# A change to a kernel

A Trainium2 kernel in raw Bass. Each change is traced through the code before it is run; then its result is given, and at the end why.

## The inputs

From the reference program:

~~~python
kernel_name = 'mk_early_fusion_d1_tok_img512_r4_073b1d'
~~~

The reference program's inputs, by name, type and shape:

~~~text
x: float32 [16, 3, 176, 208]
txt: float32 [16, 128, 128]
L0_tok_W: float32 [128, 768]
L0_tok_b: float32 [128]
L0_tok_cls_token: float32 [1, 1, 128]
L0_tok_pos_emb: float32 [1, 144, 1]
L0_attn_in_w: float32 [512, 128]
L0_attn_in_b: float32 [512]
L0_attn_conv_w: float32 [256, 1, 4]
L0_attn_conv_b: float32 [256]
L0_attn_xp_w: float32 [288, 256]
L0_attn_xp_b: float32 [288]
L0_attn_dt_w: float32 [256, 256]
L0_attn_dt_b: float32 [256]
L0_attn_A_log: float32 [256, 16]
L0_attn_D_skip: float32 [256]
L0_attn_out_w: float32 [128, 256]
L0_attn_out_b: float32 [128]
L0_attn_ln_g: float32 [128]
L0_attn_ln_b: float32 [128]
L0_ffn_Wr: float32 [128, 8]
L0_ffn_W1: float32 [8, 128, 512]
L0_ffn_b1: float32 [8, 512]
L0_ffn_W2: float32 [8, 512, 128]
L0_ffn_b2: float32 [8, 128]
~~~

## The kernel

This version passes the check below. Parts that the changes do not touch are left out, as marked.

~~~python
from contextlib import ExitStack
import concourse.bass as bass
from concourse import mybir
ALU = mybir.AluOpType
ACT = mybir.ActivationFunctionType
AX = mybir.AxisListType
F32 = mybir.dt.float32
BF16 = mybir.dt.bfloat16
I32 = mybir.dt.int32
P = 128
B = 16
NPATCH = 143
TI = NPATCH + 1
T = TI + 128
KT = 6
NH = 2
NS = 16
KC = 4
# ... lines 19 to 34 stand in the diff
    with eng.Fori(1, B // 2) as i:
        for s in range(2):
            body(i * 2 + s, s, False)
def skewed(eng, head, tail):
    head(0, 0, True)
    head(1, 1, True)
    tail(0, 0, True)
    head(2, 0, False)
    tail(1, 1, True)
    with eng.Fori(1, B // 2 - 1) as i:
        for s in range(2):
            head(i * 2 + s + 1, 1 - s, False)
            tail(i * 2 + s, s, False)
    head(B - 1, 1, False)
    tail(B - 2, 0, False)
    tail(B - 1, 1, False)
# ... lines 51 to 58 stand in the diff
        def sem(name):
            return ctx.enter_context(nc.semaphore(name))
        bank = [ctx.enter_context(nc.psum_tensor(f"bank{i}", [P, 512], F32)) for i in range(8)]
        WORK = 10952
        work = sb("work", [P, WORK])
        xn = sb("xn", [P, B, T])
        xs = sb("xs", [P, B, NH, T])
        dt = sb("dt", [P, B, NH, T])
        dtx = sb("dtx", [P, B, NH, T])
        bc = sb("bc", [96, B, T], BF16)
        vec = sb("vec", [P, NV])
        hvec = sb("hvec", [P, NV])
        ident = sb("ident", [P, P])
        sel = sb("sel", [96, 32, P], BF16)
# ... lines 73 to 82 left out
        def view(arr, off, *shape, rows=P, dtype=F32):
            size = 1
            for d in shape:
                size *= d
            v = arr[0:rows, off:off + (size if dtype != BF16 else size // 2)]
            if dtype != F32:
                v = v.bitcast(dtype)
            names = "abcd"[:len(shape)]
            return v if len(shape) == 1 else v.rearrange(
                f"p ({' '.join(names)}) -> p {' '.join(names)}", **dict(zip(names, shape)))
        hT = view(work, 0, B, T)
        oT = dt[:, :, :, :].rearrange("p b h t -> p (b h t)")[:, 0:B * T].rearrange("p (b t) -> p b t", b=B)
        class Scratch:
            def __init__(self, off=B * T):
                self.off = off
            def take(self, *shape, **kw):
                size = 1
                for d in shape:
                    size *= d
                v = view(work, self.off, *shape, **kw)
                self.off += size if kw.get("dtype") != BF16 else size // 2
                assert self.off <= WORK, self.off
                return v
            def two(self, *shape, **kw):
                return [self.take(*shape, **kw) for _ in range(2)]
# ... lines 108 to 111 left out
        stage_done = [sem(f"stage{k}_done") for k in range(9)]
        def fence(eng, k):
            eng.drain().then_inc(stage_done[k], 1)
            eng.wait_ge(stage_done[k], 4)
        passed = sem("passed")
        def apart(eng):
            eng.sem_inc(passed, 1)
        block = ctx.enter_context(nc.Block())
        consts_in, late_in, text_in, tok_mm, tok_ev = (
            sem(n) for n in ("consts_in", "late_in", "text_in", "tok_mm", "tok_ev"))
        pat_in = [sem(f"pat_in{s}") for s in range(2)]
# ... lines 123 to 131 left out
        def tok_sync(sp):
            for dst, src in EARLY:
                sp.dma_start(dst, src).then_inc(consts_in, 16)
# ... lines 135 to 143 left out
        def tok_pe(pe):
            pe.wait_ge(consts_in, 16 * len(EARLY))
            def tok(b, s, first):
# ... lines 147 to 150 left out
                for k in range(KT):
                    mm = nc.tensor.matmul(bank[s][:, 0:TI], tokw_s[:, k, :], pat[s][:, k, :], start=False,
# ... lines 153 to 155 left out
        def tok_act(act):
            def evict(b, s, first):
                act.wait_ge(tok_mm, b + 1)
                nc.scalar.copy(row(hT, b)[:, 0:TI], bank[s][:, 0:TI]).then_inc(tok_ev, 1)
# ... lines 160 to 163 left out
        class LayerNorm:
# ... lines 165 to 181 left out
            def act(self, act):
# ... lines 183 to 188 left out
                def rstd(b, s, first):
                    act.wait_ge(self.var, b + 1)
                    nc.scalar.activation(ln_log[s], bank[2 + s][:, 0:T], ACT.Ln,
                                         bias=vec[:, V_EPS:V_EPS + 1]).then_inc(self.log, 1)
# ... lines 193 to 227 left out
        def conv_pe(pe):
            pe.wait_ge(setup_ok, SETUP)
            def inproj(b, s, first):
                if not first:
                    pe.wait_ge(in_ev, b - 1)
                for h in range(NH):
                    mm = nc.tensor.matmul(bank[4 * s + h][:, 0:T], inw_s[:, h * P:(h + 1) * P], row(xn, b),
                                          start=True, stop=True)
                mm.then_inc(in_mm, 1)
            def conv(b, s, first):
# ... lines 238 to 240 left out
                for h in range(NH):
                    for k in range(KC):
                        mm = nc.tensor.matmul(bank[4 * s + 2 + h][:, 0:T], diag[:, h, k, :],
# ... lines 244 to 246 left out
        def conv_act(act):
# ... lines 248 to 250 left out
            def evict(b, s, first):
                act.wait_ge(in_mm, b + 1)
                if not first:
                    act.wait_ge(conv_mm, b - 1)
                for h in range(NH):
                    a = nc.scalar.activation(xpad[s][:, h, KC - 1:], bank[4 * s + h][:, 0:T], ACT.Identity,
                                             bias=vec[:, V_INB + h:V_INB + h + 1])
                a.then_inc(in_ev, 1)
            def gate(b, s, first):
# ... lines 260 to 262 left out
                for h in range(NH):
                    a = nc.scalar.activation(cth[s][:, h, :], bank[4 * s + 2 + h][:, 0:T], ACT.Tanh, scale=0.5,
                                             bias=hvec[:, V_CB + h:V_CB + h + 1])
                a.then_inc(conv_th, 1)
                for h in range(NH):
                    a = nc.scalar.activation(chalf[s][:, h, :], bank[4 * s + 2 + h][:, 0:T], ACT.Identity, scale=0.5,
                                             bias=hvec[:, V_CB + h:V_CB + h + 1])
# ... lines 270 to 312 left out
            def evict(b, s, first):
                act.wait_ge(xp_mm, b + 1)
                if not first:
                    act.wait_ge(dt_mm, b - 1)
                for h in range(NH):
                    a = nc.scalar.activation(dtin[s][:, h, :], bank[3 * s + 1 + h][:, 0:T], ACT.Identity,
                                             bias=vec[:, V_DTIN + h:V_DTIN + h + 1])
                a.then_inc(dtin_ev, 1)
                if not first:
                    act.wait_ge(bc_sub, 2 * b - 2)
                nc.scalar.activation(bcf[s], bank[3 * s][0:32, 0:T], ACT.Identity, bias=xpb_s[:, :]).then_inc(bcf_ev, 1)
# ... lines 324 to 389 left out
        S = {n: sem(f"scan_{n}") for n in ("bmm", "cmm", "ccopy", "clip", "logsum", "logtail", "decay", "gate", "src",
# ... lines 391 to 475 left out
        def scan_act(act):
            scan_starts(act, "act")
            act.wait_ge(h_saved, 16)
            def head(x):
                until(act, "clip", x.k)
                until(act, "state", x.k - 2)
                nc.scalar.activation(x.body(s_a[x.s]), x.body(s_u), ACT.Exp).then_inc(S["decay"], 1)
                until(act, "logtail" if x.carries else "logsum", x.k)
                nc.scalar.activation(x.flat(s_L[x.s]), x.flat(s_L[x.s]), ACT.Tanh, scale=0.5,
                                     bias=vec[:, V_LE:V_LE + 1]).then_inc(S["gate"], 1)
                until(act, "cmm", x.k)
                until(act, "out", x.k - 2)
                nc.scalar.copy(s_c[x.s][:, 0:x.gb * x.tl], bank[2 + x.s][:, 0:x.gb * x.tl]).then_inc(S["ccopy"], 1)
            tiles(act, "act", nothing, head, nothing)
        def scan_dve(dve):
# ... lines 491 to 516 left out
            def head(x):
                until(dve, "decay", x.k - 1)
                until(dve, "logsum", x.k - 1)
                if x.carried:
                    nc.vector.tensor_scalar(x.seg(s_u)[:, :, 0:1], x.carry(carryL).rearrange(
                        "p (s o) -> p s o", o=1), 1.0, None, ALU.mult).then_inc(s_pads, 1)
                for h in range(NH):
                    a = nc.vector.tensor_scalar(x.body_bh(s_u)[:, :, h, :], x.array(dt)[:, :, h, :],
                                                negA[:, h, bass.ds(x.n, 1)], LOG_FLOOR, ALU.mult, ALU.max)
                a.then_inc(S["clip"], 1)
                until(dve, "clip", x.k)
                until(dve, "inp", x.k - 2)
                nc.vector.tensor_tensor_scan(x.flat(s_L[x.s]), x.flat(s_mask), x.flat(s_u), 0.0, ALU.mult,
                                             ALU.add).then_inc(S["logsum"], 1)
                if x.carries:
                    until(dve, "logsum", x.k)
                    nc.vector.tensor_scalar(x.carry(carryL), x.seg(s_L[x.s])[:, :, x.tl:].rearrange(
                        "p s o -> p (s o)"), 1.0, None, ALU.mult).then_inc(S["logtail"], 1)
            def tail(x):
# ... lines 536 to 555 left out
        def scan_pool(pool):
            scan_starts(pool, "pool")
            pool.wait_ge(s_yD, 1)
            def sum_up(x):
# ... lines 560 to 562 left out
                nc.gpsimd.tensor_tensor(x.body_bh(s_w[x.s]), x.body_bh(s_w[x.s]), x.per_token(s_c[x.s]),
                                        ALU.mult).then_inc(S["out"], 1)
# ... lines 565 to 567 left out
                nc.gpsimd.tensor_tensor(x.array(xs), x.array(xs), x.body_bh(s_w[x.s]), ALU.add).then_inc(S["added"], 1)
            tiles(pool, "pool", nothing, nothing, sum_up)
        z_mm, z_th, z_half, z_silu, yz_ok, o_mm, o_ok, h_back = (
            sem(n) for n in ("z_mm", "z_th", "z_half", "z_silu", "yz_ok", "o_mm", "o_ok", "h_back"))
        m = Scratch()
        zth, zhalf = m.two(NH, T), m.two(NH, T)
        def gate_pe(pe):
            def z(b, s, first):
                if not first:
                    pe.wait_ge(z_half, b - 1)
                for h in range(NH):
                    mm = nc.tensor.matmul(bank[2 * s + h][:, 0:T], inw_s[:, (NH + h) * P:(NH + h + 1) * P],
                                          row(xn, b), start=True, stop=True)
                mm.then_inc(z_mm, 1)
            def outproj(b, s, first):
# ... lines 583 to 585 left out
                for k in range(NH):
                    mm = nc.tensor.matmul(bank[4 + s][:, 0:T], outw_s[:, k, :], both(dtx, b)[:, k, :],
                                          start=(k == 0), stop=(k == NH - 1))
                mm.then_inc(o_mm, 1)
            skewed(pe, z, outproj)
        def gate_act(act):
            def one(b, s, first):
# ... lines 593 to 595 left out
                for h in range(NH):
                    a = nc.scalar.activation(zth[s][:, h, :], bank[2 * s + h][:, 0:T], ACT.Tanh, scale=0.5,
                                             bias=hvec[:, V_INB + NH + h:V_INB + NH + h + 1])
                a.then_inc(z_th, 1)
                for h in range(NH):
                    a = nc.scalar.activation(zhalf[s][:, h, :], bank[2 * s + h][:, 0:T], ACT.Identity, scale=0.5,
                                             bias=hvec[:, V_INB + NH + h:V_INB + NH + h + 1])
                a.then_inc(z_half, 1)
            each_batch(act, one)
        def gate_dve(dve):
            def silu(b, s, first):
                dve.wait_ge(z_th, b + 1)
                dve.wait_ge(z_half, b + 1)
                nc.vector.scalar_tensor_tensor(both(dtx, b), zth[s], 1.0, zhalf[s], ALU.add,
                                               ALU.mult).then_inc(z_silu, 1)
                dve.wait_ge(z_silu, b + 1)
                nc.vector.tensor_tensor(both(dtx, b), both(dtx, b), both(xs, b), ALU.mult).then_inc(yz_ok, 1)
            def residual(b, s, first):
                dve.wait_ge(o_mm, b + 1)
                nc.vector.scalar_tensor_tensor(row(oT, b), bank[4 + s][:, 0:T], vec[:, V_OUTB:V_OUTB + 1],
                                               row(xn, b), ALU.add, ALU.add).then_inc(o_ok, 1)
            skewed(dve, silu, residual)
        ln_blk = LayerNorm("ln_blk", oT, oT)
        aff_ok, h2_ok = sem("aff_ok"), sem("h2_ok")
        def block_dve(dve):
            def add(b, s, first):
                dve.wait_ge(ln_blk.out, b + 1)
                nc.vector.tensor_scalar(row(oT, b), row(oT, b), vec[:, V_LNG:V_LNG + 1], vec[:, V_LNB:V_LNB + 1],
                                        ALU.mult, ALU.add).then_inc(aff_ok, 1)
                dve.wait_ge(aff_ok, b + 1)
                nc.vector.tensor_tensor(row(hT, b), row(hT, b), row(oT, b), ALU.add).then_inc(h2_ok, 1)
            dve.wait_ge(h_back, 16)
            ln_blk.dve(dve, finish=add)
        ln_moe = LayerNorm("ln_moe", hT, xn)
# ... lines 630 to 652 stand in the diff
            return smi[:, c:c + 1]
        def logits_pe(pe):
            def one(b, s, first):
                if not first:
                    pe.wait_ge(lg_ev, b - 1)
                nc.tensor.matmul(bank[s][0:E, 0:T], wr_s[:, :], row(xn, b), start=True, stop=True).then_inc(lg_mm, 1)
            each_batch(pe, one)
        def logits_act(act):
            def one(b, s, first):
                act.wait_ge(lg_mm, b + 1)
                nc.scalar.copy(row(lg, b), bank[s][0:E, 0:T]).then_inc(lg_ev, 1)
            each_batch(act, one)
        def route_sync(sp):
# ... lines 666 to 677 stand in the diff
                pe.wait_ge(rt_dve, ve)
                if ac:
# ... lines 680 to 706 stand in the diff
            dve.wait_ge(rt_pe, 1)
            did(nc.vector.tensor_reduce(rowe, bank[4][0:1, 0:P].rearrange("p (e b) -> p e b", e=E), AX.X,
                                        ALU.max))
            did(nc.vector.tensor_copy(rowx.rearrange("p (e b) -> p e b", e=E),
                                      rowe.rearrange("p (e o) -> p e o", o=1).to_broadcast([1, E, B])))
            dve.wait_ge(rt_pe, 2)
            did(nc.vector.tensor_scalar(col(C_NEG), bank[5][:, 0:1], -1.0, None, ALU.mult))
            dve.wait_ge(rt_pe, 3)
            did(nc.vector.reciprocal(col(C_INV), bank[6][:, 0:1]))
            did(nc.vector.tensor_scalar(prob, prob, col(C_INV), None, ALU.mult))
            did(nc.vector.memset(coli(C_THR), 0))
            assert n[0] == R_BITS
            with dve.Fori(0, NBITS) as i:
                nc.vector.tensor_tensor(coli(C_CAND), coli(C_THR), bitI[:, bass.ds(i, 1)],
                                        ALU.bitwise_or).then_inc(rt_cand, 1)
                dve.wait_ge(rt_cand, i + 1)
                nc.vector.tensor_scalar(flag, prob, col(C_CAND), None, ALU.is_ge, ALU.add,
                                        accum_out=col(C_CNT)).then_inc(rt_dve, 1)
                dve.wait_ge(rt_pe, i + 4)
                nc.vector.tensor_scalar(coli(C_ADD), bank[7][:, 0:1], float(CAP), bitF[:, bass.ds(i, 1)], ALU.is_ge,
                                        ALU.mult).then_inc(rt_dve, 1)
                dve.wait_ge(rt_dve, i * 3 + (R_BITS + 2))
                nc.vector.tensor_tensor(coli(C_THR), coli(C_THR), coli(C_ADD), ALU.bitwise_or).then_inc(rt_dve, 1)
                dve.wait_ge(rt_dve, i * 3 + (R_BITS + 3))
            n[0] += 3 * NBITS
            did(nc.vector.tensor_scalar(flag, prob, col(C_THR), None, ALU.is_gt))
            did(nc.vector.tensor_reduce(col(C_GT), flag, AX.X, ALU.add))
            did(nc.vector.tensor_scalar(lgr, prob, col(C_THR), None, ALU.is_equal))
            did(nc.vector.tensor_reduce(col(C_EQ), lgr, AX.X, ALU.add))
            did(nc.vector.tensor_tensor_scan(pick, ones_t, lgr, 0.0, ALU.mult, ALU.add))
            dve.wait_ge(rt_pe, 3 + NBITS + 2)
            did(nc.vector.tensor_scalar(pick, pick, bank[5][:, 0:1], bank[4][:, 0:1], ALU.add, ALU.add))
# ... lines 739 to 835 stand in the diff
            sp.wait_ge(stage_done[1], 4)
# ... lines 837 to 849 stand in the diff
                stage(pe)
# ... lines 851 to 857 stand in the diff
            for k, stage in enumerate((tok_act, ln_in.act, conv_act, steps_act, scan_act, gate_act, ln_blk.act,
                                       ln_moe.act)):
                stage(act)
# ... lines 861 to 867 stand in the diff
            for k, stage in enumerate((nothing, ln_in.dve, lambda e: (conv_setup_dve(e), conv_dve(e)), steps_dve,
                                       scan_dve, gate_dve, block_dve, ln_moe.dve)):
# ... lines 870 to 883 stand in the diff
           L0_ffn_b2):
    import ml_dtypes
    import numpy as np
    import concourse.bacc as bacc
    from concourse.bass_utils import run_bass_kernel_spmd
    f32 = np.float32
    def cols(v):
        return np.asarray(v).reshape(-1, P).T
    def halves(w):
        w = np.asarray(w)
# ... lines 894 to 897 left out
    patches = np.pad(patches, ((0, 0), (0, 0), (0, 0), (1, 0)))
    tok_cols = np.zeros((3, TI), f32)
    tok_cols[0] = np.asarray(L0_tok_pos_emb).reshape(-1)
    tok_cols[1, 0] = 1
    tok_cols[2, 1:] = 1
    xpb = np.asarray(L0_attn_xp_b)
    sel = np.zeros((3, 32, 32, P), f32)
    for j in range(32):
        sel[:, j, j] = 0.5 if j < NS else 1
# ... lines 907 to 912 stand in the diff
        "tokw": halves(np.asarray(L0_tok_W).T),
        "tok_rows": np.stack([np.ones(P, f32), np.asarray(L0_tok_cls_token).reshape(-1), np.asarray(L0_tok_b)]),
        "tok_cols": tok_cols,
# ... lines 916 to 922 stand in the diff
        "xpb": xpb[:2 * NS].reshape(-1, 1),
        "dtw": halves(np.asarray(L0_attn_dt_w).T),
        "alog": halves(L0_attn_A_log),
        "outw": halves(np.asarray(L0_attn_out_w).T),
# ... lines 927 to 937 stand in the diff
    nc = bacc.Bacc("TRN2", target_bir_lowering=False, num_devices=1)
    ins, aps = {}, {}
# ... lines 940 to 946 stand in the diff
~~~

## The check

Each version is built for the chip and then run in the instruction-level simulator with its race detector on. The run must end, and the outputs must be finite and agree with the reference within bounds. A version can fail by a data race, a semaphore race, a deadlock, NaN or inf, wrong values, a read of memory that it has not written, or a refusal by the build. The simulator fills memory that was never written with NaN and refuses most reads of bytes that still belong to an earlier tile. The race detector takes semaphore waits and drains, with what follows from them, as order. Queue order serves between TensorE's matmuls and transposes, except in the row-tile case below; on another engine it does not order a compute instruction's write after an earlier compute instruction's read, whatever the distance. It also counts as data races, when nothing orders them, two engines on one PSUM bank and 32-partition quadrant, reads included; two matmuls from different row tiles of one tiling mode into one bank and quadrant; and two Pool instructions in which different Q7 cores both read or both write the same 16 partitions, the cores being counted from each operand's start partition. A wait on an engine's compute instruction covers its earlier compute instructions. Most reads of SBUF or PSUM bytes last written under another tensor's name are refused, padding included.

## Change 1, to the kernel above

~~~diff
--- before.py
+++ after.py
@@ -19,16 +19,20 @@
 E = 8
 FT = 4
 CAP = 1024
-CHUNK = 512
+UNIT = 512
+UNITS = E * CAP // UNIT
+TPU = UNIT // P
+NG = B * T // UNIT
+SETS = 6
 LOG_FLOOR = -13.815510557964274
 LOG_EPS_HALF = 9.210340371976184
 SERIES_BELOW = 1.0 / 128
+KB = -(-T // P)
 NBITS = 30
 S_GONE = -104.0
 RANGES = [(0, 16, 16), (16, 48, 8), (64, T - 64, 2)]
 V_INB, V_CB, V_DTIN, V_DTB, V_D, V_OUTB, V_LNG, V_LNB, V_EPS, V_LE, V_B1 = 0, 4, 6, 8, 10, 12, 13, 14, 15, 16, 17
-V_B2 = V_B1 + E * FT
-NV = V_B2 + E
+NV = V_B1 + E * FT
 def each_batch(eng, body):
     body(0, 0, True)
     body(1, 1, True)
@@ -51,8 +55,9 @@
 def nothing(*_):
     pass
 def build_program(nc, patches, txt, tokw, tok_rows, tok_cols, vecs, inw, convw, xpw, xpb, dtw, alog, outw, wr,
-                  w1, w2, ident_c, sel_c, group_c, below_c, mean_c, bits_i, bits_f, out):
+                  w1, w2, b2, ident_c, sel_c, group_c, below_c, mean_c, bits_i, bits_f, iota_c, place_c, out):
     h_save = nc.dram_tensor("h_save", [P, B, T], F32, kind="Internal").ap()
+    x_rows = nc.dram_tensor("x_rows", [B * T, P], F32, kind="Internal").ap()
     with ExitStack() as ctx:
         def sb(name, shape, dt=F32):
             return ctx.enter_context(nc.sbuf_tensor(name, shape, dt))
@@ -630,23 +635,41 @@
         bigx = xs[:, :, :, :].rearrange("p b h t -> p (b h t)")
         bigd = dt[:, :, :, :].rearrange("p b h t -> p (b h t)")
         bigy = dtx[:, :, :, :].rearrange("p b h t -> p (b h t)")
-        lg_mm, lg_ev, lg_moved, rt_in, rt_pe, rt_dve, rt_act, rt_cand, wt_moved, w_in = (
-            sem(n) for n in ("lg_mm", "lg_ev", "lg_moved", "rt_in", "rt_pe", "rt_dve", "rt_act", "rt_cand", "wt_moved",
-                             "w_in"))
+        lg_mm, lg_ev, lg_moved, rt_in, rt_pe, rt_dve, rt_act, rt_cand, place_in, b2_in, w_in = (
+            sem(n) for n in ("lg_mm", "lg_ev", "lg_moved", "rt_in", "rt_pe", "rt_dve", "rt_act", "rt_cand",
+                             "place_in", "b2_in", "w_in"))
         lg = view(bigy, 0, B, T, rows=E)
-        wrow = view(bigy, 0, B * T, rows=32)
-        wq = view(bigy, B * T, B * T, rows=32, dtype=BF16)
-        wsp = bc[:, :, :].rearrange("p b t -> p (b t)")
         lgr = view(bigx, 0, T)
         prob, flag, pick, ones_t = (view(bigx, T * i, T) for i in (1, 2, 3, 4))
-        group, below = view(bigx, T * 5, P), view(bigx, T * 5 + P, P)
-        bitI, bitF = view(bigx, T * 5 + 2 * P, NBITS, dtype=I32), view(bigx, T * 5 + 2 * P + 32, NBITS)
-        sm = view(bigx, T * 5 + 2 * P + 64, 32)
+        slotI = view(bigx, T * 5, T, dtype=I32)
+        group, below = view(bigx, T * 6, P), view(bigx, T * 6 + P, P)
+        bitI, bitF = view(bigx, T * 6 + 2 * P, NBITS, dtype=I32), view(bigx, T * 6 + 2 * P + 32, NBITS)
+        sm = view(bigx, T * 6 + 2 * P + 64, 32)
         smi = sm.bitcast(I32)
-        rowv = view(bigx, T * 5 + 2 * P + 96, P, rows=1)
-        rowe = view(bigx, T * 5 + 3 * P + 96, E, rows=1)
-        rowx = view(bigx, T * 5 + 3 * P + 96 + E, P, rows=1)
-        C_MAX, C_NEG, C_SUM, C_INV, C_THR, C_CNT, C_ADD, C_CAND, C_GT, C_EQ, C_PRI, C_NEED = range(12)
+        rowe = view(bigx, T * 6 + 2 * P + 96, E, rows=1)
+        rowx = view(bigx, T * 6 + 2 * P + 96 + E, P, rows=1)
+        C_MAX, C_NEG, C_SUM, C_INV, C_THR, C_CNT, C_ADD, C_CAND, C_GT, C_EQ = range(10)
+        m = Scratch()
+        tin = {"x": m.take(UNIT), "h": m.take(UNIT)}
+        trow = {"x": m.take(TPU, P), "h": m.take(TPU, P)}
+        gath = [m.take(TPU, P), *trow.values()]
+        xe = m.two(UNIT)
+        place = m.take(E, KB * B, SETS, dtype=BF16)
+        tokT = {n: m.take(KB, P) for n in ("lo", "hi", "w")}
+        lowx = m.take(P, dtype=BF16)
+        hot_hi = m.take(KB * B, E, dtype=BF16)
+        found = m.take(P, rows=SETS * E)
+        chosen = m.take(2, CAP // P)
+        idx = m.take(E, CAP // P, dtype=I32)
+        hot_lo = [view(bigy, i * KB * B * P // 2, KB * B, P, dtype=BF16) for i in range(2)]
+        told = [view(bigy, KB * B * P + i * KB * B * SETS * 4, KB * B, SETS, 8, dtype=BF16) for i in range(2)]
+        hid = [view(bigx, 2600 + i * FT * UNIT, FT, UNIT) for i in range(2)]
+        oute = [view(bigx, 2600 + (2 * FT + i) * UNIT, TPU, P) for i in range(2)]
+        weight = view(bigx, 2600 + (2 * FT + 2) * UNIT, E, CAP // P)
+        b2_s = view(xn[:, :, :].rearrange("p b t -> p (b t)"), 0, E, P)
+        w1_s = view(bigd, 0, E, FT * P)
+        w2_s = view(bigd, E * FT * P, E, FT * P)
+        assert CAP // P == 8 and B * T % UNIT == 256
         def col(c):
             return sm[:, c:c + 1]
         def coli(c):
@@ -666,12 +689,48 @@
             sp.wait_ge(lg_ev, B)
             for e in range(E):
                 sp.dma_start(lgr[e * B:(e + 1) * B, :], lg[e:e + 1, :, :]).then_inc(lg_moved, 16)
-            sp.wait_ge(rt_dve, R_WEIGHTS)
-            for e in range(E):
-                sp.dma_start(wrow[NS + e:NS + e + 1, :].rearrange("e (b t) -> e b t", b=B),
-                             pick[e * B:(e + 1) * B, :]).then_inc(wt_moved, 16)
+        NGA = NG + 1
+        EARLY_G = 1
+        t_cp, t_mm, t_ev, t_st = ({n: sem(f"rows_{w}_{n}") for n in "xh"} for w in ("cp", "mm", "ev", "st"))
+        source = {"x": xn[:, :, :].rearrange("p b t -> p (b t)"), "h": work[:, 0:B * T]}
+        target = {"x": x_rows, "h": out}
+        def group_cp(pool, i, n=UNIT):
+            for a in "xh":
+                if not (isinstance(i, int) and i == 0):
+                    pool.wait_ge(t_mm[a], i)
+                    apart(pool)
+                nc.gpsimd.tensor_copy(tin[a][:, 0:n], source[a][:, bass.ds(i * UNIT, n)]).then_inc(t_cp[a], 1)
+        def group_mm(pe, a, i, n=UNIT):
+            pe.wait_ge(t_cp[a], i + 1)
+            if not (isinstance(i, int) and i == 0):
+                pe.wait_ge(t_ev[a], i)
+            bk = bank[2 if a == "x" else 3]
+            for j in range(n // P):
+                t = nc.tensor.transpose(bk[:, j * P:(j + 1) * P], tin[a][:, j * P:(j + 1) * P], ident[:, :])
+            t.then_inc(t_mm[a], 1)
+        def group_ev(act, i, n=UNIT):
+            for a in "xh":
+                act.wait_ge(t_mm[a], i + 1)
+                if not (isinstance(i, int) and i == 0):
+                    act.wait_ge(t_st[a], 16 * i)
+                bk = bank[2 if a == "x" else 3]
+                nc.scalar.copy(trow[a][:, 0:n // P, :], bk[:, 0:n].rearrange("p (j c) -> p j c", c=P)).then_inc(
+                    t_ev[a], 1)
+        def group_store(sp, i, n=UNIT):
+            for a in "xh":
+                sp.wait_ge(t_ev[a], i + 1)
+                sp.dma_start(target[a][bass.ds(i * UNIT, n), :].rearrange("(j p) c -> p j c", p=P),
+                             trow[a][:, 0:n // P, :]).then_inc(t_st[a], 16)
+        def rows_pool(pool):
+            with pool.Fori(0, NG) as i:
+                group_cp(pool, i)
+            group_cp(pool, NG, B * T - NG * UNIT)
+        def rows_sync(sp):
+            with sp.Fori(0, NG) as i:
+                group_store(sp, i)
+            group_store(sp, NG, B * T - NG * UNIT)
         R_BITS = 8
-        R_WEIGHTS = R_BITS + 3 * NBITS + 11
+        R_END = R_BITS + 3 * NBITS
         def route_pe(pe):
             n = [0]
             def mm(out_, lhsT, rhs, ve, ac=0):
@@ -680,27 +739,56 @@
                     pe.wait_ge(rt_act, ac)
                 n[0] += 1
                 nc.tensor.matmul(out_, lhsT, rhs, start=True, stop=True).then_inc(rt_pe, 1)
-            pe.wait_ge(rt_in, 16 * 4)
+            for i in range(EARLY_G):
+                for a in "xh":
+                    group_mm(pe, a, i)
+            pe.wait_ge(rt_in, 16 * 5)
             pe.wait_ge(rt_dve, 2)
             nc.tensor.transpose(bank[4][0:1, 0:P], col(C_MAX), ident[:, :]).then_inc(rt_pe, 1)
             mm(bank[5][:, 0:1], rowx[:, :], ident[0:1, 0:1], 4)
             mm(bank[6][:, 0:1], group, col(C_SUM), 5, 1)
-            with pe.Fori(0, NBITS) as i:
+            def bit(i):
                 pe.wait_ge(rt_dve, i * 3 + (R_BITS + 1))
                 nc.tensor.matmul(bank[7][:, 0:1], group, col(C_CNT), start=True, stop=True).then_inc(rt_pe, 1)
-            base = R_BITS + 3 * NBITS
-            mm(bank[4][:, 0:1], group, col(C_GT), base + 2)
-            mm(bank[5][:, 0:1], below, col(C_EQ), base + 4)
+            pairs = NG - EARLY_G
+            with pe.Fori(0, pairs) as i:
+                bit(i * 2)
+                group_mm(pe, "x", i + EARLY_G)
+                bit(i * 2 + 1)
+                group_mm(pe, "h", i + EARLY_G)
+            bit(pairs * 2)
+            group_mm(pe, "x", NG, B * T - NG * UNIT)
+            bit(pairs * 2 + 1)
+            group_mm(pe, "h", NG, B * T - NG * UNIT)
+            with pe.Fori(pairs * 2 + 2, NBITS) as i:
+                bit(i)
+            mm(bank[4][:, 0:1], group, col(C_GT), R_END + 2)
+            mm(bank[5][:, 0:1], below, col(C_EQ), R_END + 4)
+            mm(bank[6][:, 0:1], below, col(C_CNT), R_END + 10)
+            pe.wait_ge(t_ev["x"], NGA)
+            pe.wait_ge(t_ev["h"], NGA)
+            for j, (src, ve) in enumerate(((prob, R_END + 10), (pick, R_END + 15), (flag, R_END + 17))):
+                pe.wait_ge(rt_dve, ve)
+                for k in range(KB):
+                    w = min(P, T - k * P)
+                    t = nc.tensor.transpose(bank[j][0:w, k * P:(k + 1) * P], src[:, k * P:k * P + w], ident[:, :])
+                t.then_inc(rt_pe, 1)
+        RT_SLOTS = 3 + NBITS + 3
         def route_act(act):
+            for i in range(EARLY_G):
+                group_ev(act, i)
             act.wait_ge(rt_dve, 5)
             nc.scalar.activation(prob, lgr, ACT.Exp, bias=col(C_NEG), accum_out=col(C_SUM)).then_inc(rt_act, 1)
+            with act.Fori(EARLY_G, NG) as i:
+                group_ev(act, i)
+            group_ev(act, NG, B * T - NG * UNIT)
         def route_dve(dve):
             n = [0]
             def did(ins):
                 n[0] += 1
                 ins.then_inc(rt_dve, 1)
                 dve.wait_ge(rt_dve, n[0])
-            dve.wait_ge(rt_in, 16 * 4)
+            dve.wait_ge(rt_in, 16 * 5)
             did(nc.vector.memset(ones_t, 1.0))
             dve.wait_ge(lg_moved, 16 * E)
             did(nc.vector.tensor_reduce(col(C_MAX), lgr, AX.X, ALU.max))
@@ -739,97 +827,222 @@
             did(nc.vector.tensor_scalar(pick, pick, float(CAP), None, ALU.is_le))
             did(nc.vector.tensor_tensor(pick, pick, lgr, ALU.mult))
             did(nc.vector.tensor_tensor(pick, pick, flag, ALU.add))
-            did(nc.vector.tensor_tensor(pick, pick, prob, ALU.mult))
-            did(nc.vector.memset(wrow, 0.0))
-            assert n[0] == R_WEIGHTS
-            dve.wait_ge(wt_moved, 16 * E)
-            did(nc.vector.tensor_copy(wsp[0:32, :], wrow))
-            did(nc.vector.tensor_tensor(wrow, wrow, wsp[0:32, :], ALU.subtract))
-            did(nc.vector.tensor_copy(wq, wrow))
-            did(nc.vector.tensor_copy(wsp[32:64, :], wq))
-            did(nc.vector.tensor_tensor(wsp[64:96, :], wrow, wq, ALU.subtract))
-        hid = [view(bigx, 2600 + i * FT * CHUNK, FT, CHUNK) for i in range(2)]
-        w1_s = view(bigd, 0, E, FT * P)
-        w2_s = view(bigd, E * FT * P, E, FT * P)
-        part = [view(bigx, 2600 + 2 * FT * CHUNK + s * CHUNK, CHUNK) for s in range(2)]
-        M = {n: sem(f"moe_{n}") for n in ("hid", "gelu", "out", "wmm", "oev", "scaled", "added")}
-        stored = sem("stored")
-        hflat = work[:, 0:B * T]
-        xflat = xn[:, :, :].rearrange("p b t -> p (b t)")
-        def experts(eng, before, head, tail, after):
-            def chunk(c, n):
-                before(c, n)
-                head(c, n, 0, 0)
-                for e in range(E):
-                    if e + 1 < E:
-                        head(c, n, e + 1, (e + 1) % 2)
-                    tail(c, n, e, e % 2)
-                after(c, n)
-            with eng.Fori(0, B * T // CHUNK) as c:
-                chunk(c, CHUNK)
-            chunk(B * T // CHUNK, B * T % CHUNK)
-        def tokens(arr, c, n):
-            return arr[:, bass.ds(c * CHUNK, n)]
+            did(nc.vector.tensor_reduce(col(C_CNT), pick, AX.X, ALU.add))
+            did(nc.vector.tensor_tensor_scan(flag, ones_t, pick, 0.0, ALU.mult, ALU.add))
+            did(nc.vector.scalar_tensor_tensor(flag, pick, -2.0 * CAP, flag, ALU.mult, ALU.add))
+            dve.wait_ge(rt_pe, RT_SLOTS)
+            did(nc.vector.tensor_scalar(slotI, flag, bank[6][:, 0:1], 2.0 * CAP - 1, ALU.add, ALU.add))
+            did(nc.vector.tensor_scalar(lgr.bitcast(I32), slotI, P - 1, None, ALU.bitwise_and))
+            did(nc.vector.tensor_copy(pick, lgr.bitcast(I32)))
+            did(nc.vector.tensor_scalar(slotI, slotI, 7, None, ALU.logical_shift_right))
+            did(nc.vector.tensor_copy(flag, slotI))
+            assert n[0] == R_END + 17
+            for a in tokT.values():
+                did(nc.vector.memset(a[:, KB - 1, :], 0.0))
+            w = T - (KB - 1) * P
+            for j, a in enumerate((tokT["w"], tokT["lo"], tokT["hi"])):
+                dve.wait_ge(rt_pe, RT_SLOTS + 1 + j)
+                did(nc.vector.tensor_copy(a[:, 0:KB - 1, :], bank[j][:, 0:(KB - 1) * P].rearrange(
+                    "p (k c) -> p k c", c=P)))
+                did(nc.vector.tensor_copy(a[0:w, KB - 1, :], bank[j][0:w, (KB - 1) * P:KB * P]))
+            dve.wait_ge(place_in, 16)
+            wT = tokT["w"]
+            for i in range(3):
+                for k in range(KB):
+                    ins = nc.vector.tensor_copy(
+                        place[:, :, k * B:(k + 1) * B, 3 + i:4 + i].rearrange("p e b o -> p e (b o)"),
+                        wT[:, k, :].rearrange("p (e b) -> p e b", e=E))
+                did(ins)
+                if i < 2:
+                    for k in range(KB):
+                        part = place[:, :, k * B:(k + 1) * B, 3 + i:4 + i].rearrange("p e b o -> p e (b o)")
+                        ins = nc.vector.tensor_tensor(wT[:, k, :].rearrange("p (e b) -> p e b", e=E),
+                                                      wT[:, k, :].rearrange("p (e b) -> p e b", e=E), part,
+                                                      ALU.subtract)
+                    did(ins)
+        C = {n: sem(f"slot_{n}") for n in ("hi", "lo", "told", "mm", "cp", "tr", "sum", "idx")}
+        M = {n: sem(f"moe_{n}") for n in ("tr", "xe", "hid", "gelu", "out", "bias", "scaled")}
+        gathered, scattered = sem("gathered"), sem("scattered")
+        def hot_dve(dve, e):
+            s = e % 2
+            if e >= 2:
+                dve.wait_ge(C["mm"], e - 1)
+            if e:
+                dve.wait_ge(C["told"], e)
+            def per_tile(a, w):
+                return a[:, :, e * B:(e + 1) * B].rearrange("p k (b o) -> p k b o", o=1).to_broadcast([P, KB, B, w])
+            def over_tiles(w):
+                return lowx[:, 0:w].rearrange("p (k b w) -> p k b w", k=1, b=1).to_broadcast([P, KB, B, w])
+            nc.vector.tensor_tensor(hot_hi.rearrange("p (k b) w -> p k b w", k=KB), per_tile(tokT["hi"], 8),
+                                    over_tiles(8), ALU.is_equal).then_inc(C["hi"], 1)
+            nc.vector.tensor_tensor(hot_lo[s].rearrange("p (k b) w -> p k b w", k=KB), per_tile(tokT["lo"], P),
+                                    over_tiles(P), ALU.is_equal).then_inc(C["lo"], 1)
+            dve.wait_ge(C["hi"], e + 1)
+            nc.vector.tensor_tensor(
+                told[s],
+                hot_hi.rearrange("p t (o w) -> p t o w", o=1).to_broadcast([P, KB * B, SETS, 8]),
+                place[:, e, :, :].rearrange("p t (s o) -> p t s o", o=1).to_broadcast([P, KB * B, SETS, 8]),
+                ALU.mult).then_inc(C["told"], 1)
+        def slots_pe(pe, e):
+            s = e % 2
+            pe.wait_ge(C["lo"], e + 1)
+            pe.wait_ge(C["told"], e + 1)
+            if e:
+                pe.wait_ge(C["sum"], e)
+            def batch(b):
+                for k in range(KB):
+                    w = min(P, T - k * P)
+                    t = bass.ds(b + k * B, 1)
+                    mm = nc.tensor.matmul(bank[7][0:SETS * 8, 0:P],
+                                          told[s][0:w, t, :, :].rearrange("p o s w -> p (o s w)"),
+                                          hot_lo[s][0:w, t, :].rearrange("p o w -> p (o w)"),
+                                          start=(isinstance(b, int) and b == k == 0),
+                                          stop=(isinstance(b, int) and b == B - 1 and k == KB - 1))
+                return mm
+            batch(0)
+            batch(1)
+            with pe.Fori(1, B // 2 - 1) as i:
+                batch(i * 2)
+                batch(i * 2 + 1)
+            batch(B - 2)
+            batch(B - 1).then_inc(C["mm"], 1)
+        def slots_tr(pe, e):
+            pe.wait_ge(C["cp"], e + 1)
+            nc.tensor.transpose(bank[7][:, P:P + SETS * 8], found, ident[0:SETS * 8, 0:SETS * 8]).then_inc(C["tr"], 1)
+        def slots_act(act, e):
+            act.wait_ge(C["mm"], e + 1)
+            if e:
+                act.wait_ge(C["tr"], e)
+            nc.scalar.copy(found, bank[7][0:SETS * 8, 0:P]).then_inc(C["cp"], 1)
+        def slots_dve(dve, e):
+            dve.wait_ge(C["tr"], e + 1)
+            parts = bank[7][:, P:P + SETS * 8].rearrange("p (v s w) -> p v w s", v=2, s=3)
+            nc.vector.tensor_reduce(chosen, parts, AX.X, ALU.add).then_inc(C["sum"], 1)
+            dve.wait_ge(C["sum"], e + 1)
+            nc.vector.tensor_copy(idx[:, e, :], chosen[:, 0, :]).then_inc(C["idx"], 1)
+            nc.vector.tensor_copy(weight[:, e, :], chosen[:, 1, :]).then_inc(C["idx"], 1)
+            dve.wait_ge(C["idx"], 2 * e + 2)
+        def tile_of(u, j):
+            return u // 2, u % 2 * TPU + j
+        def moe_pool(pool):
+            def gather(u):
+                if u % 2 == 0:
+                    pool.wait_ge(C["idx"], u + 2)
+                if u >= 3:
+                    pool.wait_ge(M["tr"], u - 2)
+                for j in range(TPU):
+                    e, g = tile_of(u, j)
+                    pool.indirect_dma_start(gath[u % 3][:, j, :], None, x_rows, bass.IndirectOffsetOnAxis(
+                        ap=idx[:, e, g:g + 1], axis=0)).then_inc(gathered, 16)
+            def scatter(u):
+                pool.wait_ge(M["scaled"], u + 1)
+                if u % 2 == 0 and u:
+                    pool.wait_ge(scattered, 16 * TPU * u)
+                for j in range(TPU):
+                    e, g = tile_of(u, j)
+                    pool.indirect_dma_start(out, bass.IndirectOffsetOnAxis(ap=idx[:, e, g:g + 1], axis=0),
+                                            oute[u % 2][:, j, :], None, compute_op=ALU.add).then_inc(scattered, 16)
+            pool.wait_ge(t_st["x"], 16 * NGA)
+            pool.wait_ge(t_st["h"], 16 * NGA)
+            gather(0)
+            gather(1)
+            for u in range(UNITS):
+                if u + 2 < UNITS:
+                    gather(u + 2)
+                scatter(u)
+            pool.wait_ge(scattered, 16 * TPU * UNITS)
         def moe_pe(pe):
+            def rows_to_channels(u):
+                pe.wait_ge(gathered, 16 * TPU * (u + 1))
+                if u:
+                    pe.wait_ge(M["xe"], u)
+                for j in range(TPU):
+                    t = nc.tensor.transpose(bank[4][:, j * P:(j + 1) * P], gath[u % 3][:, j, :], ident[:, :])
+                t.then_inc(M["tr"], 1)
+            def hidden(u):
+                pe.wait_ge(M["xe"], u + 1)
+                for f in range(FT):
+                    if u:
+                        pe.wait_ge(M["gelu"], FT * (u - 1) + f + 1)
+                    nc.tensor.matmul(bank[f][:, 0:UNIT], w1_s[:, u // 2, f * P:(f + 1) * P], xe[u % 2], start=True,
+                                     stop=True).then_inc(M["hid"], 1)
+            def outputs(u):
+                if u >= 2:
+                    pe.wait_ge(M["bias"], u - 1)
+                for j in range(TPU):
+                    for f in range(FT):
+                        if j == 0:
+                            pe.wait_ge(M["gelu"], FT * u + f + 1)
+                        mm = nc.tensor.matmul(bank[5 + u % 2][:, j * P:(j + 1) * P],
+                                              hid[u % 2][:, f, j * P:(j + 1) * P],
+                                              w2_s[:, u // 2, f * P:(f + 1) * P], start=(f == 0), stop=(f == FT - 1))
+                mm.then_inc(M["out"], 1)
+            slots_pe(pe, 0)
+            slots_tr(pe, 0)
             pe.wait_ge(w_in, 32)
-            def hidden(c, n, e, s):
-                k = c * E + e
+            rows_to_channels(0)
+            for u in range(UNITS):
+                e = (u + 3) // 2
+                finds = (u % 2 == 1 or u == 0) and e < E
+                hidden(u)
+                if u + 1 < UNITS:
+                    rows_to_channels(u + 1)
+                if finds:
+                    slots_pe(pe, e)
+                    if u == 0:
+                        slots_tr(pe, e)
+                outputs(u)
+                if finds and u:
+                    slots_tr(pe, e)
+        def moe_act(act):
+            def channels(u):
+                act.wait_ge(M["tr"], u + 1)
+                if u >= 2:
+                    act.wait_ge(M["hid"], FT * (u - 1))
+                nc.scalar.copy(xe[u % 2], bank[4][:, 0:UNIT]).then_inc(M["xe"], 1)
+            def gelu(u):
+                if u >= 2:
+                    act.wait_ge(M["out"], u - 1)
                 for f in range(FT):
-                    pe.wait_ge(M["gelu"], k * FT + (f + 1))
-                    nc.tensor.matmul(bank[f][:, 0:n], w1_s[:, bass.ds(e, 1), f * P:(f + 1) * P].rearrange(
-                        "p o m -> p (o m)"), tokens(xflat, c, n), start=True, stop=True).then_inc(M["hid"], 1)
-            def outputs(c, n, e, s):
-                k = c * E + e
-                pe.wait_ge(M["scaled"], k + 1)
-                nc.tensor.matmul(bank[6 + s][:, 0:n], sel[:, bass.ds(e + NS, 1), :].rearrange("p o m -> p (o m)"),
-                                 tokens(wsp, c, n), start=True, stop=True).then_inc(M["wmm"], 1)
-                pe.wait_ge(M["oev"], k + 1)
-                for f in range(FT):
-                    pe.wait_ge(M["gelu"], k * FT + (f + 1 + FT))
-                    mm = nc.tensor.matmul(bank[4 + s][:, 0:n], w2_s[:, bass.ds(e, 1), f * P:(f + 1) * P].rearrange(
-                        "p o m -> p (o m)"), hid[s][:, f, 0:n], start=(f == 0), stop=(f == FT - 1))
-                mm.then_inc(M["out"], 1)
-            pe.sem_inc(M["out"], 2)
-            experts(pe, nothing, hidden, outputs, nothing)
-        def moe_act(act):
-            act.sem_inc(M["gelu"], FT)
-            act.sem_inc(M["oev"], 2)
-            def gelu(c, n, e, s):
-                k = c * E + e
-                act.wait_ge(M["out"], k + 1)
-                for f in range(FT):
-                    act.wait_ge(M["hid"], k * FT + (f + 1))
-                    nc.scalar.activation(hid[s][:, f, 0:n], bank[f][:, 0:n], ACT.Gelu,
-                                         bias=vec[:, bass.ds(e * FT + (V_B1 + f), 1)]).then_inc(M["gelu"], 1)
-            def evict(c, n, e, s):
-                k = c * E + e
-                act.wait_ge(M["out"], k + 3)
-                act.wait_ge(M["added"], k + 1)
-                nc.scalar.activation(part[s][:, 0:n], bank[4 + s][:, 0:n], ACT.Identity,
-                                     bias=vec[:, bass.ds(e + V_B2, 1)]).then_inc(M["oev"], 1)
-            experts(act, nothing, gelu, evict, nothing)
+                    act.wait_ge(M["hid"], FT * u + f + 1)
+                    nc.scalar.activation(hid[u % 2][:, f, :], bank[f][:, 0:UNIT], ACT.Gelu,
+                                         bias=vec[:, V_B1 + u // 2 * FT + f:V_B1 + u // 2 * FT + f + 1]).then_inc(
+                                             M["gelu"], 1)
+            slots_act(act, 0)
+            channels(0)
+            for u in range(UNITS):
+                e = (u + 3) // 2
+                gelu(u)
+                if u + 1 < UNITS:
+                    channels(u + 1)
+                if (u % 2 == 1 or u == 0) and e < E:
+                    slots_act(act, e)
         def moe_dve(dve):
-            dve.sem_inc(M["scaled"], 2)
-            dve.sem_inc(M["added"], 2)
-            def add(c, n, e, s):
-                k = c * E + e
-                dve.wait_ge(M["oev"], k + 3)
-                dve.wait_ge(M["wmm"], k + 1)
-                nc.vector.tensor_tensor(part[s][:, 0:n], part[s][:, 0:n], bank[6 + s][:, 0:n],
-                                        ALU.mult).then_inc(M["scaled"], 1)
-                dve.wait_ge(M["scaled"], k + 3)
-                dve.wait_ge(M["added"], k + 2)
-                nc.vector.tensor_tensor(tokens(hflat, c, n), tokens(hflat, c, n), part[s][:, 0:n],
-                                        ALU.add).then_inc(M["added"], 1)
-            experts(dve, nothing, nothing, add, nothing)
-        def moe_sync(sp):
-            def store(c, n):
-                sp.wait_ge(M["added"], c * E + (E + 2))
-                sp.dma_start(out[:, bass.ds(c * CHUNK, n)], tokens(hflat, c, n)).then_inc(stored, 16)
-            with sp.Fori(0, B * T // CHUNK) as c:
-                store(c, CHUNK)
-            store(B * T // CHUNK, B * T % CHUNK)
-            sp.wait_ge(stored, 16 * (B * T // CHUNK + 1))
+            def weigh(u):
+                dve.wait_ge(M["out"], u + 1)
+                if u >= 2:
+                    dve.wait_ge(scattered, 16 * TPU * (u - 1))
+                nc.vector.tensor_tensor(
+                    oute[u % 2], bank[5 + u % 2][:, 0:UNIT].rearrange("p (j c) -> p j c", c=P),
+                    b2_s[:, u // 2:u // 2 + 1, :].to_broadcast([P, TPU, P]), ALU.add).then_inc(M["bias"], 1)
+                dve.wait_ge(M["bias"], u + 1)
+                for j in range(TPU):
+                    e, g = tile_of(u, j)
+                    ins = nc.vector.tensor_scalar(oute[u % 2][:, j, :], oute[u % 2][:, j, :],
+                                                  weight[:, e, g:g + 1], None, ALU.mult)
+                ins.then_inc(M["scaled"], 1)
+            hot_dve(dve, 0)
+            slots_dve(dve, 0)
+            hot_dve(dve, 1)
+            slots_dve(dve, 1)
+            hot_dve(dve, 2)
+            dve.wait_ge(b2_in, 16)
+            for u in range(UNITS):
+                if u % 2 == 0 and u and u // 2 + 2 < E:
+                    hot_dve(dve, u // 2 + 2)
+                weigh(u)
+                if u % 2 == 1 and (u + 3) // 2 < E:
+                    slots_dve(dve, (u + 3) // 2)
         @block.sync
         def _(sp):
             tok_sync(sp)
@@ -837,13 +1050,18 @@
             sp.dma_start(h_save, hT).then_inc(h_saved, 16)
             sp.wait_ge(stage_done[4], 4)
             sp.dma_start(hT, h_save).then_inc(h_back, 16)
-            sp.wait_ge(stage_done[7], 4)
+            sp.wait_ge(stage_done[6], 4)
             for dst, src in ((group, group_c), (below, below_c), (bitI, bits_i), (bitF, bits_f)):
                 sp.dma_start(dst, src).then_inc(rt_in, 16)
             sp.dma_start(w1_s, w1).then_inc(w_in, 16)
             sp.dma_start(w2_s, w2).then_inc(w_in, 16)
+            sp.wait_ge(stage_done[7], 4)
+            sp.dma_start(lowx, iota_c).then_inc(rt_in, 16)
+            sp.dma_start(place.rearrange("p e t s -> p (e t s)"), place_c).then_inc(place_in, 16)
             route_sync(sp)
-            moe_sync(sp)
+            rows_sync(sp)
+            sp.wait_ge(t_cp["x"], NGA)
+            sp.dma_start(b2_s.rearrange("p e c -> p (e c)"), b2).then_inc(b2_in, 16)
         @block.tensor
         def _(pe):
             for k, stage in enumerate((tok_pe, ln_in.pe, conv_pe, steps_pe, scan_pe, gate_pe, ln_blk.pe, ln_moe.pe)):
@@ -851,7 +1069,6 @@
                 fence(pe, k)
             logits_pe(pe)
             route_pe(pe)
-            fence(pe, 8)
             moe_pe(pe)
         @block.scalar
         def _(act):
@@ -861,7 +1078,6 @@
                 fence(act, k)
             logits_act(act)
             route_act(act)
-            fence(act, 8)
             moe_act(act)
         @block.vector
         def _(dve):
@@ -870,14 +1086,15 @@
                 stage(dve)
                 fence(dve, k)
             route_dve(dve)
-            fence(dve, 8)
             moe_dve(dve)
         @block.gpsimd
         def _(pool):
             for k, stage in enumerate((tok_pool, nothing, nothing, steps_pool, lambda e: (e.wait_ge(h_saved, 16), scan_pool(e)),
-                                       nothing, nothing, nothing, nothing)):
+                                       nothing, nothing, nothing)):
                 stage(pool)
                 fence(pool, k)
+            rows_pool(pool)
+            moe_pool(pool)
 def kernel(x, txt, L0_tok_W, L0_tok_b, L0_tok_cls_token, L0_tok_pos_emb, L0_attn_in_w, L0_attn_in_b, L0_attn_conv_w,
            L0_attn_conv_b, L0_attn_xp_w, L0_attn_xp_b, L0_attn_dt_w, L0_attn_dt_b, L0_attn_A_log, L0_attn_D_skip,
            L0_attn_out_w, L0_attn_out_b, L0_attn_ln_g, L0_attn_ln_b, L0_ffn_Wr, L0_ffn_W1, L0_ffn_b1, L0_ffn_W2,
@@ -907,6 +1124,10 @@
     q = np.arange(P)
     same = q[:, None] // B == q[None] // B
     bits = (1 << np.arange(NBITS - 1, -1, -1)).astype(np.int32)
+    place = np.zeros((P, E, KB, B, SETS), f32)
+    place[..., 0] = q[:, None, None, None]
+    place[..., 1] = T * np.arange(B)
+    place[..., 2] = P * np.arange(KB)[:, None]
     arrays = {
         "patches": patches.transpose(0, 2, 1, 3),
         "txt": np.asarray(txt).transpose(2, 0, 1),
@@ -916,7 +1137,7 @@
         "vecs": np.concatenate([
             cols(L0_attn_in_b), cols(L0_attn_conv_b), cols(xpb[2 * NS:]), cols(L0_attn_dt_b), cols(L0_attn_D_skip),
             cols(L0_attn_out_b), cols(L0_attn_ln_g), cols(L0_attn_ln_b), const(1e-5), const(LOG_EPS_HALF),
-            cols(L0_ffn_b1), cols(L0_ffn_b2)], axis=1),
+            cols(L0_ffn_b1)], axis=1),
         "inw": np.asarray(L0_attn_in_w).T,
         "convw": np.asarray(L0_attn_conv_w).reshape(NH, P, KC).transpose(1, 0, 2).reshape(P, NH * KC),
         "xpw": halves(np.asarray(L0_attn_xp_w).T),
@@ -927,11 +1148,14 @@
         "wr": np.asarray(L0_ffn_Wr),
         "w1": np.asarray(L0_ffn_W1).transpose(1, 0, 2),
         "w2": np.asarray(L0_ffn_W2).reshape(E, FT, P, P).transpose(2, 0, 1, 3).reshape(P, E, FT * P),
+        "b2": np.broadcast_to(np.asarray(L0_ffn_b2).reshape(1, E * P), (P, E * P)),
         "ident_c": np.eye(P, dtype=f32),
         "sel_c": sel.reshape(96, 32, P).astype(ml_dtypes.bfloat16),
         "group_c": same.astype(f32),
         "below_c": (same & (q[:, None] < q[None])).astype(f32),
         "mean_c": np.full((P, P), 1 / P, f32),
+        "iota_c": np.tile(np.arange(P), (P, 1)).astype(ml_dtypes.bfloat16),
+        "place_c": place.reshape(P, -1).astype(ml_dtypes.bfloat16),
         "bits_i": np.tile(bits, (P, 1)),
         "bits_f": np.tile(bits.astype(f32), (P, 1)),
     }
@@ -940,7 +1164,7 @@
     for name, a in arrays.items():
         ins[name + "_in"] = np.ascontiguousarray(a)
         aps[name] = nc.dram_tensor(name + "_in", a.shape, mybir.dt.from_np(a.dtype), kind="ExternalInput").ap()
-    out = nc.dram_tensor("out", (P, B * T), F32, kind="ExternalOutput").ap()
+    out = nc.dram_tensor("out", (B * T, P), F32, kind="ExternalOutput").ap()
     build_program(nc, **aps, out=out)
     r = run_bass_kernel_spmd(nc, [ins], core_ids=[0])
-    return r.results[0]["out"].reshape(P, B, T).transpose(1, 2, 0)
+    return r.results[0]["out"].reshape(B, T, P)
~~~

### Trace

**1. The hunks in order.**
- Constants: `UNIT`=512, `UNITS`=16, `TPU`=4, `NG`=8, `SETS`=6, `KB`=3. `V_B2` goes.
- Arguments: `b2`, `iota_c` and `place_c` are new, and so is the DRAM tensor `x_rows` [4352,128].
- Buffers: routing views in `xs`; scratch in `work`; `hot_lo`/`told` in `dtx`; `b2_s` in `xn`; weights in `dt`.
- Row passes: `t_cp`, `t_mm`, `t_ev`, `t_st`, banks 2 and 3, into `x_rows` and `out`.
- Routing: interleaved PE/ACT work, slot numbers, three transposed maps.
- Experts: slot search in bank 7, gather, two matmul layers (banks 0-3, 5, 6, with bank 4 for transposes), weighing, accumulating scatter.
- Engine programs: earlier constant loads, stage-8 fences removed, Pool runs `rows_pool` and `moe_pool`.
- Host: new constants; output is token-major.

**2. Space.** In `work` from 4352: `tin` 1024, `trow` 1024, `gath[0]` 512, `xe` 1024, `place` 1152, `tokT` 1152, `lowx` 64, `hot_hi` 192, `found` 128, `chosen` 16, `idx` 64. That totals 6352, so the end is 10704, under 10952. In `dtx`, 6144 + 2304 = 8448 of 8704. In `xs`, small views end at 2120 and `weight` at 7784. The sums fit.

**3. Early loads.** After `stage_done[6]`, `group` and the others go into `xs` and `w1_s` over `oT`. The readers of `oT` are in stages 5 and 6. Whether `LayerNorm` scratch touches `xs` stands in omitted lines, so nothing is built on it. `lowx` and `place` lie in `work` and wait for `stage_done[7]`. `rt_in` gets 5 × 16 and both readers wait for 80, the full total.

**4. Row passes.** Group 0: Pool writes `tin`, PE waits `t_cp` ≥ 1, ACT waits `t_mm` ≥ 1, SP waits `t_ev` ≥ 1. Group 4: Pool waits `t_mm` ≥ 4, PE `t_ev` ≥ 4, ACT `t_st` ≥ 64. Group 8 carries 256 columns from 4096. Can a later store fill `t_st` early? Store i is issued only after `t_ev` ≥ i+1, and that eviction waited for 16·i, so one store per array is in flight. The count is sound. `b2_s` overwrites `xn` only after `t_cp["x"]` ≥ 9; logits readers ended before `lg_ev` = 16, which SP awaited.

**5. PE interleave.** `pairs`=7 gives bits 0 to 13, then 14 and 15 with group 8, then 16 to 29. Only bit matmuls bump `rt_pe`, so DVE's `i + 4` still fits. ACT does group 0 before waiting `rt_dve` 5, and PE starts with group 0 too, so no cycle forms.

**6. DVE counts.** After `R_END`=98: the pick sum is 9, `C_CNT` 10, scan 11, flag 12, `slotI` 13, and-mask 14, `pick` 15, shift 16, `flag` 17. The matmul with `below` is `rt_pe` 36 = `RT_SLOTS`. The transposes wait for 10, 15 and 17, and DVE reads banks 0, 1, 2 at 37, 38, 39. Bank 0's earlier logits reader is ordered through `lg_ev`, the lgr DMAs and `rt_dve` 2; bank 2's through `t_ev` ≥ 9.

**7. Slot values.** For a picked token: −2048 + count + base + 2047 = count + base − 1, within 0 to 1023. An unpicked one gets at least 2047, whose high part is at least 15, outside 0 to 7. `272*b` is 16·17·b with 17·b ≤ 255, exact in bf16, as are 128, 256 and q. The weight is split into three bf16 parts. A partial last tile reads only 16 partitions, so the zero-filled tail cannot match slot 0.

**8. Slot search.** The comparison APs have three free dimensions. `hot_lo[s]` for e ≥ 2 waits `mm` ≥ e−1; `hot_hi` waits `told` ≥ e. In bank 7, PE accumulates with one start, ACT copies after `mm`, PE transposes after `cp`, DVE reads after `tr`, and the next accumulation waits `sum`. No two engines overlap there. The K=128 and K=16 matmuls start at row 0 in different tiling modes, so they are not two row tiles of one mode.

**9. Deadlock by hand.** Slots 0 are found, `idx`=2, gathers 0 and 1 go out. At u=0 PE runs hidden(0), transposes unit 1 and finds expert 1; ACT follows in the same order. DVE reaches `idx`=4, makes hot 2, then weighs unit 0. Gather(2) needs `idx` ≥ 4 and precedes scatter(0). At u=2 gather(4) needs `idx` ≥ 6, given after weigh(1). At u=3 expert 3 was prepared at u=2. The last trips find nothing more. No cycle appears.

**10. Can a different gather meet PE's wait?** Pool runs `gather(0)` and `gather(1)` with no wait between their transfers: the `M["tr"]` wait starts at u = 3 and the `idx` wait only at even u. Each unit issues four DMAs with `.then_inc(gathered, 16)`. PE waits `pe.wait_ge(gathered, 16 * TPU * (u + 1))`, so 64 for unit 0, while 128 increments can be in flight. The Trainium skill's page "DMA: Bandwidth & Descriptors" says that engines finish independently and that two DMAs in flight sharing a semaphore let such a wait pass before the earlier one has landed. One issuing queue does not restore the order. So 48 from unit 0 plus 16 from unit 1 can satisfy 64, and PE then transposes an unlanded part of `gath[0]`. `gath` having three buffers protects the overwrite direction only. Nothing closes this.

**11. The scatter side.** DVE at u=2 waits `scattered` ≥ 64 before rewriting `oute[0]`. Scatter(0) and scatter(1) can both be in flight, since odd units do not wait. The 64 can again come from a mix. At u=3 the wait is 128, and scatter(2) is issued only after Pool itself saw 128, so that one is exact. At u=4 the mix returns. Pool's own even-unit wait asks for everything issued so far and is sound; units of one expert name distinct rows.

**12. Other expert buffers.** `xe` waits `hid` FT·(u−1), `hid` waits `out` u−1, banks 5/6 wait `bias` u−1, bank 4 waits `xe` u. `gath[1]` and `gath[2]` reuse `trow` after both `t_st` totals of 144. These close.

**13. Weighing.** Shapes, counts and arithmetic hold. The open places are the shared `gathered` and `scattered` counters, with partial thresholds while several DMAs are in flight. `gathered` is met first, at unit 0. It is a wait that different increments can meet, so a semaphore race is forecast ahead of the data race it would allow. The remaining doubt is whether the detector counts transfers of one Pool queue as ordered.

Verdict before the run: it fails with a semaphore race (chance of passing: 31 in 100).

### Result

The version failed with a semaphore race.

~~~text
SemaphoreRace: PE (I-1224) waits for semaphore $227 gathered >= 64, which can be met by Pool (I-5794) (incremented it to 16), Pool (I-5797) (incremented it to 32), Pool (I-5800) (incremented it to 48), Pool (I-5803) (incremented it to 64) and also by Pool (I-5806) (incremented it to 80), Pool (I-5809) (incremented it to 96), Pool (I-5812) (incremented it to 112), Pool (I-5815) (incremented it to 128): on hardware the wait may pass after either.
~~~

## Trying a fix

Step 10 found this fault. PE (I-1224) is unit 0's wait on `gathered`; Pool (I-5794) to (I-5803) are unit 0's gathers, (I-5806) to (I-5815) unit 1's. Step 11's partial waits on `scattered` carry the same slip. Each buffer needs its own counter.

~~~diff
--- before.py
+++ after.py
@@ -863,5 +863,6 @@
         C = {n: sem(f"slot_{n}") for n in ("hi", "lo", "told", "mm", "cp", "tr", "sum", "idx")}
         M = {n: sem(f"moe_{n}") for n in ("tr", "xe", "hid", "gelu", "out", "bias", "scaled")}
-        gathered, scattered = sem("gathered"), sem("scattered")
+        gathered = [sem(f"gathered{i}") for i in range(3)]
+        scattered = [sem(f"scattered{i}") for i in range(2)]
         def hot_dve(dve, e):
             s = e % 2
@@ -934,13 +935,15 @@
                     e, g = tile_of(u, j)
                     pool.indirect_dma_start(gath[u % 3][:, j, :], None, x_rows, bass.IndirectOffsetOnAxis(
-                        ap=idx[:, e, g:g + 1], axis=0)).then_inc(gathered, 16)
+                        ap=idx[:, e, g:g + 1], axis=0)).then_inc(gathered[u % 3], 16)
             def scatter(u):
                 pool.wait_ge(M["scaled"], u + 1)
                 if u % 2 == 0 and u:
-                    pool.wait_ge(scattered, 16 * TPU * u)
+                    for done in scattered:
+                        pool.wait_ge(done, 16 * TPU * (u // 2))
                 for j in range(TPU):
                     e, g = tile_of(u, j)
                     pool.indirect_dma_start(out, bass.IndirectOffsetOnAxis(ap=idx[:, e, g:g + 1], axis=0),
-                                            oute[u % 2][:, j, :], None, compute_op=ALU.add).then_inc(scattered, 16)
+                                            oute[u % 2][:, j, :], None, compute_op=ALU.add).then_inc(
+                                                scattered[u % 2], 16)
             pool.wait_ge(t_st["x"], 16 * NGA)
             pool.wait_ge(t_st["h"], 16 * NGA)
@@ -951,8 +954,9 @@
                     gather(u + 2)
                 scatter(u)
-            pool.wait_ge(scattered, 16 * TPU * UNITS)
+            for done in scattered:
+                pool.wait_ge(done, 16 * TPU * (UNITS // 2))
         def moe_pe(pe):
             def rows_to_channels(u):
-                pe.wait_ge(gathered, 16 * TPU * (u + 1))
+                pe.wait_ge(gathered[u % 3], 16 * TPU * (u // 3 + 1))
                 if u:
                     pe.wait_ge(M["xe"], u)
@@ -1022,5 +1026,5 @@
                 dve.wait_ge(M["out"], u + 1)
                 if u >= 2:
-                    dve.wait_ge(scattered, 16 * TPU * (u - 1))
+                    dve.wait_ge(scattered[u % 2], 16 * TPU * (u // 2))
                 nc.vector.tensor_tensor(
                     oute[u % 2], bank[5 + u % 2][:, 0:UNIT].rearrange("p (j c) -> p j c", c=P),
~~~

`gather(u + 3)` follows PE's transpose of unit u through `M["tr"]`, so each `gathered` counter has one unit in flight and every wait asks for its full total. `scatter(u + 2)` follows `weigh(u + 2)`, which waited for unit u, so `scattered` closes likewise. Three more semaphores are used. The main remaining risk is a fault hidden so far, such as accumulating DMAs into `out` whose distinct rows the detector might not tell apart. Passing is more likely than not. Chance of passing: 73 in 100.

The patched version passed the check.

The run confirms that the version with both counters split passes; it was not run on a chip. The patch cures the fault: each wait now takes the full total of its own buffer. It gives up no overlap, since the gathers of two units can still be in flight and odd units still scatter without the even-unit wait. The feared confusion of rows in `out` did not arise. No run tested the `scattered` edits alone.

## Why change 1 failed

For a wait for at least a count of DMA increments, an uncounted increment is safe only when it is ordered after the wait or after the increments that the wait counted; unit 1's gathers were ordered after neither. That is the tools' rule, and a chip has the same hazard through its independently finishing engines. Before the change the experts read tokens already in SBUF, and `stored` was awaited only at its full total.

The trace in hindsight. The forecast was right, and step 10 decided it. Its 128 is also the right bound, since `gather(2)` needs `C["idx"]` ≥ 4, which follows PE's wait for unit 0.

Step 3 has one slip that changes nothing: in the printed code stage 5 only writes `oT` (`residual`), and stage 6 reads it. The result settles step 13's doubt as far as the wait goes: the increments of two units' gathers on one Pool queue are not counted as ordered.

Step 11's second fault was not reported by any run. By the code it was real, and the patched version does not have it: `weigh` waits on `scattered[u % 2]`, and `scatter(u)`, the next to count on that semaphore, follows that wait through `M["scaled"]`.

To carry over. When a change adds multi-buffered DMAs that count on one semaphore, list the increments that the consumer's wait does not count. If one of them is ordered neither after the wait nor after the increments that the wait counts, the wait does not identify the buffer that landed. One way out is a semaphore for each buffer slot, with the next DMA on the slot ordered after the earlier wait.
